# A change to a kernel

A Trainium2 kernel in raw Bass. Each change is traced through the code before it is run; then its result is given, and at the end why.

## The inputs

From the reference program:

~~~python
kernel_name = 'mk_adaln_ffn_d2_seqx_r8_a4fa26'
~~~

The reference program's inputs, by name, type and shape:

~~~text
x: float32 [4, 256, 128]
cond_1024: float32 [4, 128]
L0_cond_w_q: float32 [128, 128]
L0_cond_b_q: float32 [128]
L0_cond_w_k: float32 [128, 128]
L0_cond_b_k: float32 [128]
L0_cond_w_v: float32 [128, 128]
L0_cond_b_v: float32 [128]
L0_cond_w_o: float32 [128, 128]
L0_cond_b_o: float32 [128]
L0_cond_w_f1: float32 [128, 512]
L0_cond_b_f1: float32 [512]
L0_cond_w_f2: float32 [512, 128]
L0_cond_b_f2: float32 [128]
L0_cond_w_ada: float32 [128, 768]
L0_cond_b_ada: float32 [768]
L0_ffn_gate_w: float32 [64, 128]
L0_ffn_gate_bias: float32 [64]
L0_ffn_We_gate: float32 [64, 128, 64]
L0_ffn_We_up: float32 [64, 128, 64]
L0_ffn_We_down: float32 [64, 64, 128]
L0_ffn_Ws_gate: float32 [128, 64]
L0_ffn_Ws_up: float32 [128, 64]
L0_ffn_Ws_down: float32 [64, 128]
L1_cond_base_up: float32 [128, 128]
L1_cond_base_down: float32 [128, 128]
L1_cond_ln_gamma: float32 [128]
L1_cond_ln_beta: float32 [128]
L1_cond_W1: float32 [128, 128]
L1_cond_bias1: float32 [128]
L1_cond_W2: float32 [128, 4096]
L1_cond_bias2: float32 [4096]
L1_ffn_w_gate: float32 [384, 128]
L1_ffn_w_up: float32 [384, 128]
L1_ffn_w_down: float32 [128, 384]
~~~

## The kernel

This version passes the check below. Parts that the changes do not touch are left out, as marked.

~~~python
import math
from contextlib import ExitStack
import numpy as np
import concourse.bass as bass
from concourse import mybir
F32 = mybir.dt.float32
F32R = mybir.dt.float32r
I32 = mybir.dt.int32
ALU = mybir.AluOpType
ACT = mybir.ActivationFunctionType
X = mybir.AxisListType.X
EPS = 1e-7
MAX_TANH = float(np.float32(1.0 - 1e-5))
A_MAX = math.atanh(MAX_TANH)
# ... lines 15 to 21 left out
def program(nc, a, out, cw_dram):
    x_d = a["x"].rearrange("b s d -> (b s) d")
    B, S, D = a["x"].shape
    TOK = B * S
    P = 128
    NT = TOK // P
    TB = S // P
    NH, HD = 16, D // 16
    C_HEAD = _beta(HD / 2, 0.5) / _beta(D / 2, 0.5)
    FF = a["L0_cond_w_f1"].shape[1]
    KF = FF // P
    NE = a["L0_ffn_gate_w"].shape[0]
# ... lines 34 to 37 left out
    R = 8
# ... lines 39 to 41 left out
    HALF = 512
    PAIRS = NE // 2
    RING = 4
# ... lines 45 to 48 left out
    with ctx:
# ... lines 50 to 52 left out
        def sem(name):
            if name not in sems:
                sems[name] = ctx.enter_context(nc.semaphore(name))
            return sems[name]
        PS = ctx.enter_context(nc.psum_tensor("PS", [P, 8, HALF], F32))
# ... lines 58 to 68 left out
        w_o = sb("w_o", [P, D])
# ... lines 70 to 85 left out
        bias2 = sb("bias2", [P, 4, R])
# ... lines 87 to 95 left out
        uT = sb("uT", [P, TOK])
        xT = sb("xT", [P, TOK])
        SQ = sb("SQ", [P, 3 * NT * D])
        qkv = sb("qkv", [P, 3, NT, D])
        BIG1 = sb("BIG1", [P, 2, NT * NH * 4 * HD])
        BIG2 = sb("BIG2", [P, NT * NH * 32])
        pexp = sb("pexp", [P, 4, 2 * HALF])
        qkT = sb("qkT", [P, 2, 2, 4, S], F32R)
        oT_sb = sb("oT_sb", [P, 2, S])
        o_acc = sb("o_acc", [P, NT, NH, 9])
        st = sb("st", [P, 64, NT])
        nh = sb("nh", [P, 4, 3 * NT * NH + 3 * NT])
        ar, wv, x1, tmp = (pexp[:, i, :].rearrange("p (t d) -> p t d", t=NT) for i in range(4))
        w2 = BIG2[:, :]
        qs = BIG1[:, 0, :].rearrange("p (t h c d) -> p t h c d", t=NT, h=NH, c=4)
        ks = BIG1[:, 1, :].rearrange("p (t h c d) -> p t h c d", t=NT, h=NH, c=4)
        vs = BIG2[:, :].rearrange("p (t h c) -> p t h c", t=NT, h=NH)
        f1 = BIG1[:, 0, :].rearrange("p (t n) -> p t n", t=NT)
        f1T = BIG1[:, 1, :].rearrange("p (k n) -> p k n", k=KF)
        ringw = BIG1[:, 0, 0:RING * 3 * P].rearrange("p (s k n) -> p s k n", s=RING, k=3)
        ringc = BIG1[:, 1, :].rearrange("p (s n) -> p s n", s=RING)
        sil = SQ[:, 0:2 * HALF].rearrange("p (s n) -> p s n", s=2)
        tb = SQ[:, 2 * HALF:4 * HALF].rearrange("p (s n) -> p s n", s=2)
        hb = SQ[:, 4 * HALF:6 * HALF].rearrange("p (s n) -> p s n", s=2)
        hsplit = qkT[:, :, :, :, :].rearrange("p a b g n -> p (a b g n)")\
            .rearrange("p (s c n) -> p s c n", s=4, c=2)
        hTs = sb("hTs", [P, 2, TOK], F32R)
        wsplit = sb("wsplit", [P, WS, 3, 2, P], F32R)
# ... lines 124 to 129 stand in the diff
        cst = sb("cst", [B, 16])
        cT = sb("cT", [P, B])
        hcT = sb("hcT", [P, B])
        nhf = nh[:, :, :].rearrange("p a n -> p (a n)")
        low = nhf[:, 0:HALF].rearrange("p (k b r) -> p k b r", k=4, b=B)
        lowT = nhf[:, HALF:2 * HALF].rearrange("p (k n) -> p k n", k=4)
        oaf = o_acc[:, :, :, :].rearrange("p t h c -> p (t h c)")
        down_e = oaf[:, 0:HALF].rearrange("p (b n) -> p b n", b=B)
        up_e = oaf[:, HALF:2 * HALF].rearrange("p (b n) -> p b n", b=B)
        gateF = BIG1[:, 0, 0:MI * TOK].rearrange("p (m n) -> p m n", m=MI)
        upF = BIG1[:, 1, 0:MI * TOK].rearrange("p (m n) -> p m n", m=MI)
        sgF = SQ[:, :].rearrange("p (m n) -> p m n", m=MI)
        g2F = qkv[:, :, :, :].rearrange("p a t d -> p a (t d)")
        x1T = xc[:, :, :].rearrange("p t d -> p (t d)")
        midT = ar[:, :, :].rearrange("p t d -> p (t d)")
# ... lines 145 to 147 left out
        res = ar
# ... lines 149 to 153 left out
        def flat(t):
            return t[:, :, :].rearrange("p t d -> p (t d)")
        def over_d(v, n=NT, d=D):
            return v.unsqueeze(2).to_broadcast([P, n, d])
        def ada_of(i):
            return ada[:, :, i * D:(i + 1) * D].unsqueeze(2).to_broadcast([P, B, TB, D])
# ... lines 160 to 165 left out
        HT = 4
        W = HT * NH
        def qk_parts(n, k):
            tiles = slice(HT * n, HT * n + HT)
            v = qkv[:, k, tiles, :].rearrange("p t (h d) -> p (t h) d", d=HD).unsqueeze(2).to_broadcast([P, W, 2, HD])
            parts = (qs, ks)[k][:, tiles, :, :, :].rearrange("p t h c d -> p (t h) c d")
# ... lines 172 to 175 left out
        def pair_weights(sp, j, e0):
            for k, name in ((0, "L0_ffn_We_gate"), (1, "L0_ffn_We_up")):
                sp.dma_start(ringw[:, j, k, :].rearrange("p (e f) -> p e f", e=2),
                             a[name][bass.ds(e0, 2)].rearrange("e h f -> h e f")).then_inc(sem(f"w_loaded{j}"), 16)
            sp.dma_start(ringw[:, j, 2, :],
                         a["L0_ffn_We_down"][bass.ds(e0, 2)].rearrange("e f h -> (e f) h"))\
                .then_inc(sem(f"w_loaded{j}"), 16)
        def pair_mix(sp, j, e0):
            for k in range(2):
                sp.dma_start(ringc[64 * k:64 * k + 64, j, :],
                             cw_dram[bass.ds(e0 + k, 1), :].to_broadcast([64, TOK]))\
                    .then_inc(sem(f"mix_loaded{j}"), 16)
        @block.sync
        def _(sp):
            def load(dst, src, s):
                sp.dma_start(dst, src).then_inc(sem(s), 16)
            def row(name):
# ... lines 193 to 195 left out
            load(ln_g[:, :], row("L1_cond_ln_gamma").to_broadcast([B, D]), "ld_cond")
            load(ln_b[:, :], row("L1_cond_ln_beta").to_broadcast([B, D]), "ld_cond")
            load(b_ada[:, :], row("L0_cond_b_ada"), "ld_bada")
            load(w_ada[:, :], a["L0_cond_w_ada"], "ld_ada")
            for i, k in enumerate("qkv"):
                load(w_qkv[:, i, :], a[f"L0_cond_w_{k}"], "ld_qkv")
                load(b_qkv[:, i, :], row(f"L0_cond_b_{k}").to_broadcast([P, D]), "ld_bqkv")
            load(w1[:, :], a["L1_cond_W1"], "ld_w1")
            sp.dma_start(bias1[:, :], a["L1_cond_bias1"].rearrange("(n a) -> n a", a=1),
                         allow_slow_non_contiguous=True).then_inc(sem("ld_w1"), 16)
            load(bias2[:, :, :], a["L1_cond_bias2"].rearrange("(k d r) -> d k r", k=4, r=R), "ld_b2")
            load(base_down[:, :], a["L1_cond_base_down"], "ld_b2")
# ... lines 208 to 212 left out
            load(w_o[:, :], a["L0_cond_w_o"], "ld_o")
            load(b_o[:, :], row("L0_cond_b_o").to_broadcast([P, D]), "ld_o")
            load(w_f1[:, :], a["L0_cond_w_f1"], "ld_f1")
            load(b_f1[:, :], row("L0_cond_b_f1").to_broadcast([P, FF]), "ld_f1")
            load(w_f2[:, :, :], a["L0_cond_w_f2"].rearrange("(k p) n -> p k n", p=P), "ld_f2")
            load(b_f2[:, :], row("L0_cond_b_f2").to_broadcast([P, D]), "ld_f2")
            load(gate_b[:, :], row("L0_ffn_gate_bias").to_broadcast([P, NE]), "ld_gb")
            load(ws_gate[:, :], a["L0_ffn_Ws_gate"], "ld_sh")
            load(ws_up[:, :], a["L0_ffn_Ws_up"], "ld_sh")
            load(ws_down[:, :], a["L0_ffn_Ws_down"], "ld_sh")
            sp.wait_ge(sem("values_mm"), B * NH // 4)
            load(w2, a["L1_cond_W2"], "ld_w2")
# ... lines 225 to 235 stand in the diff
                    pair_weights(sp, j, 2 * (RING * (it + 1) + j))
                    sp.wait_ge(sem("h_done"), 2 * (RING * it + j + 1))
                    pair_mix(sp, j, 2 * (RING * (it + 1) + j))
            out_t = out.rearrange("b s d -> (b s) d").rearrange("(t p) d -> p t d", p=P)
            for n in range(2):
                sp.wait_ge(sem("res_ready"), n + 1)
                sp.dma_start(out_t[:, 4 * n:4 * n + 4, :], res[:, 4 * n:4 * n + 4, :]).then_inc(sem("stored"), 16)
            sp.wait_ge(sem("stored"), 32)
        @block.gpsimd
        def _(pool):
# ... lines 246 to 259 left out
            G.memset(vs[:, :, :, HD:HD + 1].rearrange("p t h c -> p (t h) c"), 1.0).then_inc(sem("v_ones"), 1)
# ... lines 261 to 272 left out
            G.memset(low, 0.0).then_inc(sem("low_zero"), 1)
# ... lines 274 to 279 left out
            def expert_pair(it, j, peeled=False):
                pool.wait_ge(sem(f"mix_loaded{j}"), 32 * (it + 1))
                for par in range(2):
                    mixed(2 * (RING * it + j) + par, par, j, wait_slot=not (peeled and j == 0))
# ... lines 284 to 290 left out
        def _(pe):
            T = nc.tensor
# ... lines 293 to 300 left out
            T.transpose(PS[:, 5, 0:B], cond[:, :], ident[0:B, 0:B]).then_inc(sem("condT_mm"), 1)
# ... lines 302 to 314 left out
            T.transpose(PS[:, 5, P:P + NE], gate_w[:, :], ident[0:NE, 0:NE]).then_inc(sem("bup_mm"), 1)
            def transposed(src, ready, n, done, count=1):
                pe.wait_ge(sem(ready), count * (n + 1))
                for t in range(4 * n, 4 * n + 4):
                    m = T.transpose(PS[:, n, (t % 4) * P:(t % 4 + 1) * P], src[:, t, :], ident[:, :])
                m.then_inc(sem(done), 1)
# ... lines 321 to 336 left out
            def qk_transposes(n):
                t, src = n // 2, (qs, ks)[n % 2]
                pe.wait_ge(sem("qks_ready"), 2 * (t // HT) + n % 2 + 1)
# ... lines 340 to 347 left out
            NU = NH // 2
# ... lines 349 to 374 left out
            def o_transposes(grp):
                pe.wait_ge(sem("oT_copied"), grp + 1)
                if grp >= 1:
                    pe.wait_ge(sem("o_copied"), grp)
                for i in range(TB):
                    m = T.transpose(PS[:, 7, (grp % 2) * S + i * P:(grp % 2) * S + (i + 1) * P],
# ... lines 381 to 391 left out
            NGRP = B * NU // 2
            for grp in range(NGRP):
                scores(2 * grp)
                if grp + 4 < NGRP:
# ... lines 396 to 400 left out
                scores(2 * grp + 1)
                if grp >= 1:
                    values(grp - 1)
# ... lines 404 to 419 stand in the diff
            pe.wait_ge(sem("ld_w1"), 32)
            T.matmul(PS[:, 4, 16:16 + B], w1[:, :], cT[:, :], start=True, stop=True).then_inc(sem("hc_mm"), 1)
            pe.wait_ge(sem("wq_a"), 9)
            for i in range(9):
                m = T.transpose(PS[:, 5 + i // 4, (i % 4) * P:(i % 4 + 1) * P], q_w[:, i, :], ident[:, :])
# ... lines 425 to 428 left out
            w2v = w2.rearrange("p (k d r) -> p k d r", k=4, r=R)
            for k in range(4):
                for r in range(R):
                    m = T.matmul(PS[:, 5, :].rearrange("p (k b r) -> p k b r", k=4, b=B)[:, k, :, r],
                                 w2v[:, k, :, r], hcT[:, :], start=True, stop=True)
            m.then_inc(sem("low_mm"), 1)
            pe.wait_ge(sem("low_ready"), 1)
            for k in range(4):
                m = T.transpose(PS[:, 6, k * P:(k + 1) * P], low[:, k, :, :].rearrange("p b r -> p (b r)"),
# ... lines 438 to 440 left out
            for b in range(B):
                r0 = 32 * b
                T.matmul(PS[:, 4 + b, 0:P], lowT[r0:r0 + R, 2, :], lowT[r0:r0 + R, 3, :], start=True, stop=True)
                m = T.matmul(PS[:, 4 + b, P:2 * P], lowT[r0:r0 + R, 1, :], lowT[r0:r0 + R, 0, :],
# ... lines 445 to 457 left out
            def f2(t):
                if t % 2 == 0:
                    pe.wait_ge(sem("f1T_ready"), t // 2 + 1)
                else:
                    pe.wait_ge(sem("f1T_odd"), t // 2 + 1)
# ... lines 463 to 468 left out
            for t in range(NT):
                pe.wait_ge(sem("f1_raw"), t + 1)
                for k in range(KF):
                    m = T.transpose(PS[:, (t + 4) % 8, k * P:(k + 1) * P], f1[:, t, k * P:(k + 1) * P], ident[:, :])
# ... lines 473 to 479 left out
            for t in range(NT):
                if t % 4 == 0:
                    pe.wait_ge(sem("hT_ready"), t // 4 + 1)
                m = T.matmul(PS[:, 4, t * NE:(t + 1) * NE], hT[:, t * P:(t + 1) * P], gate_wT[:, :],
# ... lines 484 to 486 left out
            for par in range(2):
                tok = slice(par * HALF, (par + 1) * HALF)
                T.matmul(PS[0:64, par, :], ws_gate[:, :], hT[:, tok], start=True, stop=True).then_inc(sem("gate_mm"), 1)
                T.matmul(PS[0:64, 2 + par, :], ws_up[:, :], hT[:, tok], start=True, stop=True)\
                    .then_inc(sem("up_mm"), 1)
            pe.wait_ge(sem("cw_ready"), 1)
# ... lines 493 to 499 stand in the diff
                    m = T.matmul(dst, w[:, cw_, 0:n], x[:, cx, :], start=(start and i == 0), stop=(stop and i == 2),
                                 skip_group_check=skip)
                return m
            def gate_up(q, par, j, first=False):
                x = hTs[:, :, par * HALF:(par + 1) * HALF]
# ... lines 505 to 512 left out
            for par in range(2):
                pe.wait_ge(sem("shared_done"), par + 1)
                T.matmul(PS[:, 4 + par, :], ws_down[:, :], hb[0:64, par, :], start=True, stop=False,
# ... lines 516 to 573 left out
            for m in range(MI):
                pe.wait_ge(sem("oq_ready"), m + 1)
                for t in range(NT):
                    mm = T.matmul(PS[:, t // 4, (t % 4) * P:(t % 4 + 1) * P], gateF[:, m, t * P:(t + 1) * P],
# ... lines 578 to 581 left out
        def _(act):
            A = nc.scalar
            def copy_out(dst, bank, mm, value, done):
                act.wait_ge(sem(mm), value)
                A.activation(dst, PS[:, bank, :], ACT.Copy).then_inc(sem(done), 1)
            def tile_squares(src, region, row, done, bias=None, ready=None):
                for t in range(NT):
                    if ready:
                        act.wait_ge(sem(ready[0]), ready[1] + t)
                    kw = {} if bias is None else {"bias": st[:, bias, t:t + 1]}
                    A.activation(SQ[:, region * TOK + t * D:region * TOK + (t + 1) * D], src[:, t, :], ACT.Square,
                                 accum_out=st[:, row, t:t + 1], **kw).then_inc(sem(done), 1)
# ... lines 594 to 596 left out
            A.activation(condT[:, :], PS[:, 5, 0:B], ACT.Copy).then_inc(sem("condT_ready"), 1)
            def norm_parts(k, src):
                act.wait_ge(sem("mean_ready"), k + 1)
                tile_squares(src, 1, 2, "sqc_ready", bias=1)
# ... lines 601 to 612 stand in the diff
            norm_parts(0, xt)
            act.wait_ge(sem("ada_mm"), 1)
            A.activation(ada[:, :, 0:2 * D], PS[:, 2:4, :].rearrange("p a (b n) -> p (a b) n", b=2), ACT.Copy)\
                .then_inc(sem("ada_ready"), 1)
            act.wait_ge(sem("bup_mm"), 1)
            A.activation(base_upT[:, :], PS[:, 5, 0:P], ACT.Copy).then_inc(sem("bup_ready"), 1)
            A.activation(gate_wT[:, :], PS[:, 5, P:P + NE], ACT.Copy).then_inc(sem("bup_ready"), 1)
            for n in range(2):
                copy_out(uT[:, n * HALF:(n + 1) * HALF], n, "u1T_mm", n + 1, "u1T_ready")
            normed(0)
            act.wait_ge(sem("nu_read"), 1)
            for t in range(NT):
                act.wait_ge(sem("qkv_raw"), t + 1)
                A.activation(SQ[:, :].rearrange("p (k t d) -> p k t d", k=3, t=NT)[:, :, t, :], qkv[:, :, t, :],
                             ACT.Square).then_inc(sem("sqh_ready"), 1)
            for k in range(2):
                act.wait_ge(sem("qk_scaled"), k + 1)
                v, hi, lo = qk_parts(0, k)
                A.activation(hi.bitcast(F32R), v, ACT.Copy).then_inc(sem("qk_high"), 1)
# ... lines 632 to 645 stand in the diff
                tile_squares(wv, 1, 19, "sqwv_ready")
                if k == 0:
                    act.wait_ge(sem("wqT_mm"), 1)
                    A.activation(q_wT[:, :, :].rearrange("p k n -> p (k n)"),
                                 PS[:, 5:8, :].rearrange("p a n -> p (a n)")[:, 0:9 * P], ACT.Copy)\
                        .then_inc(sem("wqT_ready"), 1)
                act.wait_ge(sem("na_ready"), k + 1)
                A.activation(st[:, 24, :], st[:, 23, :], ACT.Tanh).then_inc(sem("tanh_ready"), 1)
            for n in range(2):
                copy_out(uT[:, n * HALF:(n + 1) * HALF], n, "ohT_mm", n + 1, "ohT_ready")
            act.wait_ge(sem("cT_mm"), 1)
            A.activation(cT[:, :], PS[:, 4, 0:B], ACT.Copy).then_inc(sem("cT_ready"), 1)
            act.wait_ge(sem("hc_mm"), 1)
            A.activation(hcT[:, :], PS[:, 4, 16:16 + B], ACT.Gelu, bias=bias1[:, 0:1]).then_inc(sem("hcT_ready"), 1)
# ... lines 660 to 662 left out
            for n in range(2):
                copy_out(uT[:, n * HALF:(n + 1) * HALF], n, "u2T_mm", n + 1, "u2T_ready")
            normed(1)
            for t in range(NT):
# ... lines 667 to 671 left out
                A.activation(SQ[:, TOK + t % 2 * FF:TOK + (t % 2 + 1) * FF], f1[:, t, :], ACT.Square,
                             accum_out=st[:, 40, t:t + 1]).then_inc(sem("sqf_ready"), 1)
                if t % 2 == 0:
                    act.wait_ge(sem("f1T_mm"), t + 1)
                    A.activation(f1T[:, :, t * P:(t + 1) * P], PS[:, (t + 4) % 8, :].rearrange("p (k n) -> p k n", k=KF),
                                 ACT.Copy).then_inc(sem("f1T_ready"), 1)
            projected(1)
            for j in range(AHEAD):
                act.wait_ge(sem(f"w_loaded{j}"), 48)
                A.activation(wsplit[:, j, :, 0, :], ringw[:, j, :, :], ACT.Copy).then_inc(sem("w_high"), 1)
            for n in range(2):
                copy_out(hT[:, n * HALF:(n + 1) * HALF], n, "hT_mm", n + 1, "hT_ready")
            act.wait_ge(sem("route_mm"), 1)
            A.activation(RT[:, 0:NT * NE], PS[:, 4, :], ACT.Sigmoid).then_inc(sem("logits_read"), 1)
            for n in range(2):
                act.wait_ge(sem("hT_ready"), n + 1)
                A.activation(hTs[:, 0, n * HALF:(n + 1) * HALF], hT[:, n * HALF:(n + 1) * HALF], ACT.Copy)\
                    .then_inc(sem("hTs_high"), 1)
            def silu(q, par, m):
                act.wait_ge(sem("gate_mm"), q + 1)
                A.activation(sil[0:m, par, :], PS[0:m, par, :], ACT.Silu).then_inc(sem("silu_done"), 1)
            def high(r, par, slot, wait_slot=True):
                act.wait_ge(sem("h_done"), r + 1)
                if wait_slot:
                    act.wait_ge(sem("down_mm"), r - 1)
# ... lines 697 to 705 stand in the diff
                act.wait_ge(sem("t_done"), r + 1)
                silu(r + 2, par, P)
            def split_high(p, nj, turn, wait_slot=True):
# ... lines 709 to 711 left out
                A.activation(wsplit[:, nj, :, 0, :], ringw[:, nj, :, :], ACT.Copy).then_inc(sem("w_high"), 1)
            def expert_units(it, first=False, last=False):
                for k in range(STEP):
# ... lines 715 to 718 left out
                    if k % 2 == 1 and not (last and j >= RING - AHEAD):
                        split_high(RING * it + j, (j + AHEAD) % RING, it + 1 + (j + AHEAD) // RING,
# ... lines 721 to 727 left out
            for n in range(2):
                act.wait_ge(sem("mid_mm"), n + 1)
                A.activation(midT[:, n * HALF:(n + 1) * HALF], PS[:, n, :], ACT.Gelu).then_inc(sem("mid_ready"), 1)
# ... lines 731 to 737 left out
            rounded(cq[:, HALF:TOK], cF[:, HALF:TOK], 0).then_inc(sem("cr_ready"), 1)
# ... lines 739 to 752 left out
            A.activation(sig_round[:, :], magic[:, :], ACT.Sigmoid).then_inc(sem("sig_table"), 1)
# ... lines 754 to 775 left out
        def _(dve):
            V = nc.vector
            steps = [0]
            def step(ins):
                steps[0] += 1
                ins.then_inc(sem("dve_step"), 1)
                dve.wait_ge(sem("dve_step"), steps[0])
            def go(ins):
                steps[0] += 1
                ins.then_inc(sem("dve_step"), 1)
            def settle():
                dve.wait_ge(sem("dve_step"), steps[0])
            def tell(ins, name, value):
                ins.then_inc(sem(name), 1)
                dve.wait_ge(sem(name), value)
            def rsqrt_guess(y, s):
                step(V.tensor_scalar(y.bitcast(I32), s.bitcast(I32), -0.5, RSQRT_GUESS, ALU.mult, ALU.add))
            def rsqrt_newton(y, s, t):
                step(V.tensor_tensor(t, y, y, ALU.mult))
                step(V.scalar_tensor_tensor(t, t, -0.5, s, ALU.mult, ALU.mult))
                step(V.scalar_tensor_tensor(y, t, 1.5, y, ALU.add, ALU.mult))
            def rsqrt(y, s, t):
                rsqrt_guess(y, s)
                for _ in range(3):
                    rsqrt_newton(y, s, t)
            def clamp_factor(r, n2, t, most=1.0):
# ... lines 802 to 807 stand in the diff
                tell(V.tensor_scalar(s[:, 1, :], s[:, 1, :], -1.0 / D, None, ALU.mult), "mean_ready", k + 1)
                dve.wait_ge(sem("sqx_ready"), NT * (k + 1))
                step(V.tensor_scalar(s[:, 3, :], s[:, 0, :], EPS * EPS, None, ALU.max))
# ... lines 811 to 814 left out
                step(V.reciprocal(s[:, 8, :], s[:, 7, :]))
                tell(V.scalar_tensor_tensor(s[:, 9, :], s[:, 6, :], 1.0, s[:, 8, :], ALU.add, ALU.mult),
                     "ratio_ready", k + 1)
                step(V.tensor_tensor(s[:, 11, :], s[:, 6, :], s[:, 6, :], ALU.mult))
                step(V.tensor_scalar(s[:, 12, :], s[:, 11, :], 1.0 / 15, None, ALU.mult))
                for c in (13, 11, 9, 7, 5, 3):
# ... lines 821 to 826 stand in the diff
                step(V.tensor_tensor(s[:, 12, :], s[:, 12, :], s[:, 13, :], ALU.mult))
                step(V.tensor_tensor(s[:, 10, :], s[:, 10, :], s[:, 12, :], ALU.add))
                step(V.tensor_tensor(s[:, 11, :], s[:, 10, :], s[:, 10, :], ALU.mult))
# ... lines 830 to 834 left out
                for t in range(NT):
                    go(V.tensor_scalar(u[:, t, :], src[:, t, :], s[:, 1, t:t + 1], s[:, 12, t:t + 1],
# ... lines 837 to 840 left out
                for n in range(2):
                    b = slice(2 * n, 2 * n + 2)
                    tell(V.tensor_tensor(by_batch(u)[:, b], by_batch(u)[:, b], ada_of(shift)[:, b], ALU.add),
                         f"u{k + 1}_ready", n + 1)
            def norm_clamp(k):
                dve.wait_ge(sem("squ_ready"), k + 1)
                tell(V.tensor_reduce(st[:, 15, :], SQ[:, 0:TOK].rearrange("p (t d) -> p t d", t=NT), X, ALU.add),
                     "nu_read", k + 1)
                clamp_factor(st[:, 14, :], st[:, 15, :], st[:, 16, :])
# ... lines 850 to 866 left out
            def head_norms(n):
                sq, inv, scr = head_stats(n)
                dve.wait_ge(sem("sqh_ready"), HT * (n + 1))
# ... lines 870 to 904 left out
            for k in range(2):
                tell(scaled(0, k), "qk_scaled", k + 1)
            for k in range(2):
                dve.wait_ge(sem("qk_high"), k + 1)
                v, hi, lo = qk_parts(0, k)
                tell(V.tensor_tensor(lo.bitcast(F32R), v, hi, ALU.subtract), "qks_ready", k + 1)
            def qkT_copy(n):
                b, i, k = n // (2 * TB), n // 2 % TB, n % 2
                dve.wait_ge(sem("qkT_mm"), n + 1)
                if n % (2 * TB) == 0 and b >= 2:
                    dve.wait_ge(sem("scores_mm"), NH // 2 * (b - 1))
                V.tensor_copy(qkT[:, b % 2, k, :, i * P:(i + 1) * P],
                              PS[:, qkT_bank(n), :].rearrange("p (g n) -> p g n", g=4)).then_inc(sem("qkT_ready"), 1)
            NU = NH // 2
            def o_copy(grp):
                b, g = grp // 4, grp % 4
                dve.wait_ge(sem("o_mm"), grp + 1)
                for i in range(TB):
                    m = V.tensor_copy(o_acc[:, b * TB + i, 4 * g:4 * g + 4, :],
                                      PS[:, 7, (grp % 2) * S + i * P:(grp % 2) * S + (i + 1) * P]
                                      .rearrange("p (h c) -> p h c", h=4)[:, :, 0:HD + 1])
                m.then_inc(sem("o_copied"), 1)
            for n in range(2 * TB):
# ... lines 928 to 933 stand in the diff
                    dve.wait_ge(sem("ld_cond"), 48)
                    step(V.tensor_reduce(cst[:, 0:1], cond[:, :], X, ALU.add))
                    step(V.tensor_scalar(cst[:, 1:2], cst[:, 0:1], 1.0 / D, None, ALU.mult))
                elif part == 1:
                    step(V.tensor_scalar(c_cond[:, :], cond[:, :], cst[:, 1:2], None, ALU.subtract))
                    step(V.tensor_tensor(csq[:, :], c_cond[:, :], c_cond[:, :], ALU.mult))
                elif part == 2:
                    step(V.tensor_reduce(cst[:, 2:3], csq[:, :], X, ALU.add))
                    step(V.tensor_scalar(v, cst[:, 2:3], 1.0 / D, 1e-5, ALU.mult, ALU.add))
                    rsqrt_guess(y, v)
                elif part <= 5:
                    rsqrt_newton(y, v, t)
                elif part == 6:
                    step(V.scalar_tensor_tensor(c_cond[:, :], c_cond[:, :], y, ln_g[:, :], ALU.mult, ALU.mult))
                else:
                    tell(V.tensor_tensor(c_cond[:, :], c_cond[:, :], ln_b[:, :], ALU.add), "ccond_ready", 1)
# ... lines 950 to 954 left out
            for grp in range(NGRP):
                if grp + 4 < NGRP:
# ... lines 957 to 963 left out
                elif grp == 1:
                    head_factors(1)
                elif grp <= 3:
# ... lines 967 to 998 stand in the diff
                for t in range(NT):
                    if t % 4 == 0:
                        dve.wait_ge(sem(mm), t // 4 + 1)
# ... lines 1002 to 1014 stand in the diff
                V.tensor_tensor(down_e[:, :, :], PS[:, 4:8, 0:P],
                                base_down[:, :].unsqueeze(1).to_broadcast([P, B, D]), ALU.add)\
                    .then_inc(sem("eff_ready"), 1)
                V.tensor_tensor(up_e[:, :, :], PS[:, 4:8, P:2 * P],
                                base_upT[:, :].unsqueeze(1).to_broadcast([P, B, D]), ALU.add)\
                    .then_inc(sem("eff_ready"), 1)
            def gyro(k, src, gate, dst):
                s = st
# ... lines 1023 to 1025 left out
                tell(V.tensor_tensor(by_batch(wv), by_batch(ar), ada_of(gate), ALU.mult), "wv_ready", k + 1)
                step(V.tensor_tensor(tmp[:, :, :], src[:, :, :], wv[:, :, :], ALU.mult))
                go(V.tensor_reduce(s[:, 17, :], tmp[:, :, :], X, ALU.add))
                go(V.tensor_scalar(s[:, 28, :], s[:, 0, :], -1.0, 1.0, ALU.mult, ALU.add))
# ... lines 1030 to 1032 left out
                step(V.tensor_scalar(both, both, EPS * EPS, None, ALU.max))
                rsqrt(s[:, 20:22, :], both, s[:, 32:34, :])
                go(V.tensor_scalar(s[:, 22, :], s[:, 20, :], A_MAX, 1.0, ALU.mult, ALU.min))
                step(V.tensor_tensor(s[:, 23, :], s[:, 19, :], s[:, 21, :], ALU.mult))
                step(V.tensor_tensor(s[:, 23, :], s[:, 23, :], s[:, 22, :], ALU.mult))
                tell(V.tensor_scalar(s[:, 23, :], s[:, 23, :], EPS, None, ALU.max), "na_ready", k + 1)
                step(V.reciprocal(s[:, 25, :], s[:, 23, :]))
                step(V.tensor_tensor(s[:, 22, :], s[:, 22, :], s[:, 25, :], ALU.mult))
                dve.wait_ge(sem("tanh_ready"), k + 1)
                go(V.tensor_tensor(s[:, 26, :], s[:, 24, :], s[:, 24, :], ALU.mult))
                step(V.tensor_tensor(s[:, 22, :], s[:, 22, :], s[:, 24, :], ALU.mult))
                step(V.tensor_tensor(s[:, 25, :], s[:, 22, :], s[:, 17, :], ALU.mult))
                go(V.tensor_tensor(s[:, 29, :], s[:, 26, :], s[:, 0, :], ALU.mult))
                step(V.tensor_scalar(s[:, 25, :], s[:, 25, :], 2.0, 1.0, ALU.mult, ALU.add))
                go(V.tensor_tensor(s[:, 28, :], s[:, 28, :], s[:, 22, :], ALU.mult))
                go(V.tensor_tensor(s[:, 27, :], s[:, 25, :], s[:, 26, :], ALU.add))
                step(V.tensor_tensor(s[:, 29, :], s[:, 29, :], s[:, 25, :], ALU.add))
                step(V.tensor_scalar(s[:, 29, :], s[:, 29, :], EPS, None, ALU.max))
                step(V.reciprocal(s[:, 25, :], s[:, 29, :]))
                go(V.tensor_tensor(s[:, 27, :], s[:, 27, :], s[:, 25, :], ALU.mult))
                step(V.tensor_tensor(s[:, 28, :], s[:, 28, :], s[:, 25, :], ALU.mult))
                for t in range(NT):
                    go(V.tensor_scalar(tmp[:, t, :], src[:, t, :], s[:, 27, t:t + 1], None, ALU.mult))
                settle()
                for t in range(NT):
                    V.scalar_tensor_tensor(dst[:, t, :], wv[:, t, :], s[:, 28, t:t + 1], tmp[:, t, :],
                                           ALU.mult, ALU.add).then_inc(sem(f"sum{k}_ready"), 1)
# ... lines 1060 to 1066 stand in the diff
            dve.wait_ge(sem("ld_f1"), 32)
            def f1T_odd(t):
                dve.wait_ge(sem("f1T_mm"), t + 1)
                V.tensor_copy(f1T[:, :, t * P:(t + 1) * P], PS[:, (t + 4) % 8, :].rearrange("p (k n) -> p k n", k=KF))\
                    .then_inc(sem("f1T_odd"), 1)
            for t in range(NT):
# ... lines 1073 to 1080 stand in the diff
            project("f2_mm", 4, b_f2, "ld_f2", st[:, 14, :])
            gyro(1, x1, G2, hmoe)
            for j in range(AHEAD):
# ... lines 1084 to 1088 left out
            NTE = NT * NE
            prob = RT[:, 0:NTE]
            biased = RT[:, NTE:2 * NTE]
            step(V.tensor_tensor(biased.rearrange("p (t e) -> p t e", t=NT), prob.rearrange("p (t e) -> p t e", t=NT),
                                 gate_b[:, :].unsqueeze(1).to_broadcast([P, NT, NE]), ALU.add))
# ... lines 1094 to 1097 left out
            go(V.tensor_tensor(a1, grp[:, :, 0:4], grp[:, :, 4:8], ALU.max))
            step(V.tensor_tensor(b1, grp[:, :, 0:4], grp[:, :, 4:8], ALU.min))
            for w in (2, 1):
                t1 = RT[:, 4 * NTE:4 * NTE + G8 * w].rearrange("p (g e) -> p g e", e=w)
                go(V.tensor_tensor(t1, a1[:, :, 0:w], a1[:, :, w:2 * w], ALU.min))
                go(V.tensor_tensor(b1[:, :, 0:w], b1[:, :, 0:w], b1[:, :, w:2 * w], ALU.max))
# ... lines 1104 to 1152 left out
            V.memset(st[:, 42, :], 0.0).then_inc(sem("t_done"), 2)
# ... lines 1154 to 1215 left out
            integers(cq[:, 0:HALF], cq[:, 0:HALF]).then_inc(sem("cq_ready"), 1)
            dve.wait_ge(sem("cr_ready"), 1)
            integers(cq[:, HALF:TOK], cq[:, HALF:TOK]).then_inc(sem("cq_ready"), 1)
# ... lines 1219 to 1288 left out
    cw = nc.dram_tensor("cw_dram", (inputs["L0_ffn_gate_w"].shape[0], shape[0] * shape[1]),
                        _mybir.dt.float32, kind="Internal").ap()
# ... lines 1291 to 1293 left out
~~~

## The check

Each version is built for the chip and then run in the instruction-level simulator with its race detector on. The run must end, and the outputs must be finite and agree with the reference within bounds. A version can fail by a data race, a semaphore race, a deadlock, NaN or inf, wrong values, a read of memory that it has not written, or a refusal by the build. The simulator fills memory that was never written with NaN and refuses most reads of bytes that still belong to an earlier tile. The race detector takes semaphore waits and drains, with what follows from them, as order. Queue order serves between TensorE's matmuls and transposes, except in the row-tile case below; on another engine it does not order a compute instruction's write after an earlier compute instruction's read, whatever the distance. It also counts as data races, when nothing orders them, two engines on one PSUM bank and 32-partition quadrant, reads included; two matmuls from different row tiles of one tiling mode into one bank and quadrant; and two Pool instructions in which different Q7 cores both read or both write the same 16 partitions, the cores being counted from each operand's start partition. A wait on an engine's compute instruction covers its earlier compute instructions. Most reads of SBUF or PSUM bytes last written under another tensor's name are refused, padding included.

## Change 1, to the kernel above

~~~diff
--- before.py
+++ after.py
@@ -124,6 +124,7 @@
         hmoe = u
         hT = uT
         cwT = ada[0:NE, :, :].rearrange("p b n -> p (b n)")[:, 0:TOK]
+        ohs = qkv[:, 0, :, :].rearrange("p t (h d) -> p (t h) d", d=HD)
         RT = qkv[:, :, :, :].rearrange("p a t d -> p (a t d)")
         c_cond = sb("c_cond", [B, D])
         csq = sb("csq", [B, D])
@@ -225,11 +226,13 @@
             sp.wait_ge(sem("f2_mm"), 2)
             for j in range(RING):
                 pair_weights(sp, j, 2 * j)
-            sp.wait_ge(sem("cwT_ready"), 1)
-            sp.dma_start(cw_dram, cwT[:, :]).then_inc(sem("cw_stored"), 16)
-            sp.wait_ge(sem("cw_stored"), 16)
+            sp.wait_ge(sem("cwT_ready"), 2)
+            sp.dma_start(cw_dram[0:2 * RING, :], cwT[0:2 * RING, :]).then_inc(sem("cw_first"), 16)
+            sp.dma_start(cw_dram[2 * RING:NE, :], cwT[2 * RING:NE, :]).then_inc(sem("cw_stored"), 16)
+            sp.wait_ge(sem("cw_first"), 16)
             for j in range(RING):
                 pair_mix(sp, j, 2 * j)
+            sp.wait_ge(sem("cw_stored"), 16)
             with sp.Fori(0, PAIRS // RING - 1) as it:
                 for j in range(RING):
                     sp.wait_ge(sem("w_split"), RING * it + j + 1)
@@ -404,16 +407,17 @@
             values(NGRP - 1)
             o_transposes(NGRP - 2)
             o_transposes(NGRP - 1)
-            for n in range(2):
-                transposed(u, "oh_ready", n, "ohT_mm")
             pe.wait_ge(sem("ld_o"), 32)
-            for t in range(NT):
-                if t % 4 == 0:
-                    pe.wait_ge(sem("ohT_ready"), t // 4 + 1)
-                m = T.matmul(PS[:, 2 + t // 4, (t % 4) * P:(t % 4 + 1) * P], uT[:, t * P:(t + 1) * P], w_o[:, :],
-                             start=True, stop=True)
-                if t % 4 == 3:
-                    m.then_inc(sem("wo_mm"), 1)
+            def wo(n):
+                pe.wait_ge(sem("ohT_ready"), n + 1)
+                for t in range(HT * n, HT * n + HT):
+                    m = T.matmul(PS[:, 2 + n, (t % 4) * P:(t % 4 + 1) * P], uT[:, t * P:(t + 1) * P], w_o[:, :],
+                                 start=True, stop=True)
+                m.then_inc(sem("wo_mm"), 1)
+            transposed(u, "oh_ready", 0, "ohT_mm")
+            wo(0)
+            transposed(u, "oh_ready", 1, "ohT_mm")
+            wo(1)
             pe.wait_ge(sem("ccond_ready"), 1)
             T.transpose(PS[:, 4, 0:B], c_cond[:, :], ident[0:B, 0:B]).then_inc(sem("cT_mm"), 1)
             pe.wait_ge(sem("cT_ready"), 1)
@@ -493,7 +497,8 @@
             for t in range(NT):
                 m = T.transpose(PS[0:NE, 6 + t // 4, (t % 4) * P:(t % 4 + 1) * P],
                                 tmp[:, :, 0:NE][:, t, :], ident[:, :])
-            m.then_inc(sem("cwT_mm"), 1)
+                if t % 4 == 3:
+                    m.then_inc(sem("cwT_mm"), 1)
             pe.wait_ge(sem("logits_read"), 1)
             def three_pass(dst, w, x, n, start, stop, skip=False):
                 for i, (cw_, cx) in enumerate(((0, 0), (0, 1), (1, 0))):
@@ -601,12 +606,12 @@
                 if k == 0:
                     for n in range(2):
                         copy_out(xT[:, n * HALF:(n + 1) * HALF], 6 + n, "xT_mm", n + 1, "xT_ready")
+                act.wait_ge(sem("ratio_ready"), k + 1)
+                A.activation(st[:, 10, :], st[:, 9, :], ACT.Ln).then_inc(sem("ln_ready"), 1)
                 if k == 1:
                     act.wait_ge(sem("lowT_mm"), 1)
                     A.activation(lowT[:, :, :].rearrange("p k n -> p (k n)"), PS[:, 6, :], ACT.Copy)\
                         .then_inc(sem("lowT_ready"), 1)
-                act.wait_ge(sem("ratio_ready"), k + 1)
-                A.activation(st[:, 10, :], st[:, 9, :], ACT.Ln).then_inc(sem("ln_ready"), 1)
             def normed(k):
                 act.wait_ge(sem(f"u{k + 1}_ready"), 2)
                 A.activation(SQ[:, 0:TOK], flat(u), ACT.Square).then_inc(sem("squ_ready"), 1)
@@ -632,14 +637,20 @@
             for b in range(B):
                 act.wait_ge(sem("ada2_mm"), b + 1)
                 A.activation(ada[:, b, 2 * D:6 * D], PS[:, ADA_BANKS[b], :], ACT.Copy).then_inc(sem("ada2_ready"), 1)
+            def head_squares(n):
+                act.wait_ge(sem("on_ready"), n + 1)
+                A.activation(SQ[:, n * HALF:(n + 1) * HALF],
+                             ohs[:, n * W:(n + 1) * W, :].rearrange("p n d -> p (n d)"), ACT.Square)\
+                    .then_inc(sem("sqo_ready"), 1)
             for n in range(B * NH // 2):
                 act.wait_ge(sem("scores_mm"), n + 1)
                 if n >= 4:
                     act.wait_ge(sem("values_mm"), (n - 4) // 2 + 1)
                 A.activation(pexp[:, n % 4, :], PS[:, 2 * (n % 2):2 * (n % 2) + 2, :].rearrange("p a n -> p (a n)"),
                              ACT.Exp, scale=1.0 / math.sqrt(HD)).then_inc(sem("exp_done"), 1)
-            act.wait_ge(sem("on_ready"), 1)
-            A.activation(SQ[:, 0:TOK], flat(ar), ACT.Square).then_inc(sem("sqo_ready"), 1)
+                if n == B * NH // 2 - 10:
+                    head_squares(0)
+            head_squares(1)
             def projected(k):
                 tile_squares(ar, 0, 18, "sqar_ready", ready=("ar_ready", NT * k + 1))
                 act.wait_ge(sem("wv_ready"), k + 1)
@@ -697,9 +708,10 @@
                 A.activation(hsplit[:, slot, 0, :], hb[:, par, :], ACT.Copy).then_inc(sem("hi_done"), 1)
             silu(0, 0, 64)
             silu(1, 1, 64)
-            act.wait_ge(sem("cwT_mm"), 1)
-            A.activation(cwT[:, :], PS[0:NE, 6:8, :].rearrange("p a n -> p (a n)"), ACT.Copy)\
-                .then_inc(sem("cwT_ready"), 1)
+            for n in range(2):
+                act.wait_ge(sem("cwT_mm"), n + 1)
+                A.activation(cwT[:, n * HALF:(n + 1) * HALF], PS[0:NE, 6 + n, :], ACT.Copy)\
+                    .then_inc(sem("cwT_ready"), 1)
             UNITS = 2 * PAIRS
             STEP = 8
             def silu_routed(r, par):
@@ -802,6 +814,13 @@
                 step(V.tensor_scalar(n2, n2, EPS * EPS, None, ALU.max))
                 rsqrt(r, n2, t)
                 step(V.tensor_scalar(r, r, A_MAX, most, ALU.mult, ALU.min))
+            def low_bias():
+                dve.wait_ge(sem("low_mm"), 1)
+                dve.wait_ge(sem("low_zero"), 1)
+                dve.wait_ge(sem("ld_b2"), 32)
+                tell(V.tensor_tensor(low[:, :, :, 0:R],
+                                     PS[:, 5, :].rearrange("p (k b r) -> p k b r", k=4, b=B)[:, :, :, 0:R],
+                                     bias2[:, :, :].unsqueeze(2).to_broadcast([P, 4, B, R]), ALU.add), "low_ready", 1)
             def hyper_norm(k, src, shift, scale1):
                 s = st
                 step(V.tensor_reduce(s[:, 1, :], src[:, :, :], X, ALU.add))
@@ -821,6 +840,8 @@
                     step(V.scalar_tensor_tensor(s[:, 12, :], s[:, 12, :], 1.0 / c, s[:, 11, :], ALU.add, ALU.mult))
                 step(V.tensor_scalar(s[:, 12, :], s[:, 12, :], 1.0, None, ALU.add))
                 step(V.tensor_scalar(s[:, 13, :], s[:, 6, :], 0.25, None, ALU.is_lt))
+                if k == 1:
+                    low_bias()
                 dve.wait_ge(sem("ln_ready"), k + 1)
                 step(V.scalar_tensor_tensor(s[:, 10, :], s[:, 10, :], 0.5, s[:, 4, :], ALU.mult, ALU.mult))
                 step(V.tensor_tensor(s[:, 12, :], s[:, 12, :], s[:, 10, :], ALU.subtract))
@@ -928,6 +949,36 @@
                 qkT_copy(n)
             v_scaled(0)
             NGRP = B * NU // 2
+            def head_outputs(n, part):
+                h = slice(n * W, (n + 1) * W)
+                tiles = slice(HT * n, HT * n + HT)
+                rs, n2, fh, sc = (nh[:, i, h] for i in range(4))
+                oh = ohs[:, h, :]
+                oa = o_acc[:, tiles, :, :].rearrange("p t h c -> p (t h) c")
+                if part == 0:
+                    dve.wait_ge(sem("o_copied"), NGRP // 2 * (n + 1))
+                    step(V.reciprocal(rs, oa[:, :, HD:HD + 1].rearrange("p n c -> p (n c)")))
+                    tell(V.tensor_tensor(oh, oa[:, :, 0:HD], rs.unsqueeze(2).to_broadcast([P, W, HD]), ALU.mult),
+                         "on_ready", n + 1)
+                elif part == 1:
+                    dve.wait_ge(sem("sqo_ready"), n + 1)
+                    step(V.tensor_reduce(n2, SQ[:, n * HALF:(n + 1) * HALF].rearrange("p (n d) -> p n d", d=HD),
+                                         X, ALU.add))
+                    go(V.tensor_copy(rs, n2))
+                    step(V.tensor_scalar(n2, n2, EPS * EPS, None, ALU.max))
+                    rsqrt_guess(fh, n2)
+                elif part <= 4:
+                    rsqrt_newton(fh, n2, sc)
+                elif part == 5:
+                    step(V.tensor_scalar(fh, fh, A_MAX, 1.0, ALU.mult, ALU.min))
+                    step(V.tensor_scalar(fh, fh, 1.0 / C_HEAD, None, ALU.mult))
+                    tell(V.tensor_tensor(u[:, tiles, :].rearrange("p t (h d) -> p (t h) d", d=HD), oh,
+                                         fh.unsqueeze(2).to_broadcast([P, W, HD]), ALU.mult), "oh_ready", n + 1)
+                else:
+                    step(V.tensor_tensor(sc, fh, fh, ALU.mult))
+                    step(V.tensor_tensor(sc, sc, rs, ALU.mult))
+                    step(V.tensor_reduce(st[:, 15, tiles], sc.rearrange("p (t h) -> p t h", h=NH), X, ALU.add))
+            HEAD_PARTS = 7
             def cond_norm(part):
                 y, v, t = cst[:, 4:5], cst[:, 3:4], cst[:, 5:6]
                 if part == 0:
@@ -967,32 +1018,16 @@
                     split_qk(1, grp - 2)
                 elif grp == 4:
                     v_scaled(1)
-                elif grp >= NGRP - 8:
-                    cond_norm(grp - (NGRP - 8))
+                if grp >= NGRP - 12 and grp < NGRP - 4:
+                    cond_norm(grp - (NGRP - 12))
+                if grp >= NGRP - HEAD_PARTS:
+                    head_outputs(0, grp - (NGRP - HEAD_PARTS))
             oT_copy(NGRP - 1)
             o_copy(NGRP - 2)
             o_copy(NGRP - 1)
             dve.wait_ge(sem("o_copied"), NGRP)
-            TH = NT * NH
-            rs, oh = nh[:, 0, 0:TH], ar[:, :, :].rearrange("p t (h d) -> p (t h) d", d=HD)
-            oa = o_acc[:, :, :, :].rearrange("p t h c -> p (t h) c")
-            step(V.reciprocal(rs, oa[:, :, HD:HD + 1].rearrange("p n c -> p (n c)")))
-            tell(V.tensor_tensor(oh, oa[:, :, 0:HD], rs.unsqueeze(2).to_broadcast([P, TH, HD]), ALU.mult),
-                 "on_ready", 1)
-            n2, fh, sc = nh[:, 1, 0:TH], nh[:, 2, 0:TH], nh[:, 3, 0:TH]
-            dve.wait_ge(sem("sqo_ready"), 1)
-            step(V.tensor_reduce(n2, SQ[:, 0:TOK].rearrange("p (n d) -> p n d", d=HD), X, ALU.add))
-            step(V.tensor_copy(rs, n2))
-            clamp_factor(fh, n2, sc)
-            step(V.tensor_scalar(fh, fh, 1.0 / C_HEAD, None, ALU.mult))
-            for n in range(2):
-                h = slice(n * TH // 2, (n + 1) * TH // 2)
-                tell(V.tensor_tensor(u[:, 4 * n:4 * n + 4, :].rearrange("p t (h d) -> p (t h) d", d=HD), oh[:, h, :],
-                                     fh[:, h].unsqueeze(2).to_broadcast([P, TH // 2, HD]), ALU.mult),
-                     "oh_ready", n + 1)
-            step(V.tensor_tensor(sc, fh, fh, ALU.mult))
-            step(V.tensor_tensor(sc, sc, rs, ALU.mult))
-            step(V.tensor_reduce(st[:, 15, :], sc.rearrange("p (t h) -> p t h", h=NH), X, ALU.add))
+            for part in range(HEAD_PARTS):
+                head_outputs(1, part)
             clamp_factor(st[:, 14, :], st[:, 15, :], st[:, 16, :])
             def project(mm, bank, bias, load_sem, factor):
                 dve.wait_ge(sem(load_sem), 32)
@@ -1002,13 +1037,6 @@
                     V.scalar_tensor_tensor(ar[:, t, :], PS[:, bank + t // 4, (t % 4) * P:(t % 4 + 1) * P],
                                            factor[:, t:t + 1], bias[:, :], ALU.mult, ALU.add)\
                         .then_inc(sem("ar_ready"), 1)
-            def low_bias():
-                dve.wait_ge(sem("low_mm"), 1)
-                dve.wait_ge(sem("low_zero"), 1)
-                dve.wait_ge(sem("ld_b2"), 32)
-                tell(V.tensor_tensor(low[:, :, :, 0:R],
-                                     PS[:, 5, :].rearrange("p (k b r) -> p k b r", k=4, b=B)[:, :, :, 0:R],
-                                     bias2[:, :, :].unsqueeze(2).to_broadcast([P, 4, B, R]), ALU.add), "low_ready", 1)
             def effective():
                 dve.wait_ge(sem("eff_mm"), 1)
                 dve.wait_ge(sem("bup_ready"), 2)
@@ -1060,7 +1088,6 @@
                 dve.wait_ge(sem(f"sum{k}_ready"), NT)
             project("wo_mm", 2, b_o, "ld_o", st[:, 14, :])
             gyro(0, xt, G1, x1)
-            low_bias()
             hyper_norm(1, x1, SH2, SC2)
             effective()
             norm_clamp(1)
@@ -1073,8 +1100,8 @@
                 dve.wait_ge(sem("f1_mm"), t + 1)
                 V.scalar_tensor_tensor(f1[:, t, :], PS[:, (t + 4) % 8, :], st[:, 14, t:t + 1], b_f1[:, :],
                                        ALU.mult, ALU.add).then_inc(sem("f1_raw"), 1)
-                if t % 2 == 0 and t >= 2:
-                    f1T_odd(t - 1)
+                if t >= NT - 3:
+                    f1T_odd(2 * (t - (NT - 3)) + 1)
             f1T_odd(NT - 1)
             dve.wait_ge(sem("sqf_ready"), NT)
             clamp_factor(st[:, 14, :], st[:, 40, :], st[:, 16, :])
~~~

### Trace

1. The hunks in order.
 - `ohs`: a new view of `qkv[:, 0]`, [P, 128, 8].
 - Sync: `cwT` goes out in two DMAs (`cw_first`, `cw_stored`), waiting `cwT_ready` 2.
 - PE: `wo(n)` is interleaved with the `oh` transposes, banks 0 to 3, sems `ohT_ready`, `wo_mm`.
 - PE: `cwT_mm` now increments twice.
 - ACT: the `Ln` moves before the `lowT` copy.
 - ACT: `head_squares(n)` into `SQ` halves, the first after exp 22.
 - ACT: `cwT` copied in halves from banks 6 and 7.
 - DVE: `low_bias` moves into `hyper_norm(1)`.
 - DVE: `head_outputs(n, part)` on `nh`, `ohs`, `u`, `st[:, 15]`, replacing the single block after attention.
 - DVE: `cond_norm` runs at groups 4 to 11.
 - DVE: `f1T_odd` runs at t = 5, 6, 7 and after the loop.

2. Constants: `base_down` and `ada` cover B batches; `PS[:, 4:8, 0:P]` against `[P, B, D]` gives B = 4. `u` in 8 tiles gives NT = 8, TB = 2, S = 256. NU = 8, NGRP = 16, W = 64, TOK = 1024. Exp runs n = 0..31.

3. Does `ohs` overwrite q values still needed? Its first write is part 0 at group 16 - 7 = 9. The split of the second half runs on groups 2 and 3. `qk_transposes(8)` waits `qks_ready` 3 and n = 9 waits 4, and `qkT_copy(12)`, made from group 8's turn, waits `qkT_mm` 13. The q and k parts are therefore finished before group 9. ACT's squares of `qkv` were waited for through `sqh_ready`. `ohs` bytes are written before `head_squares(0)` by `tell(..., "on_ready", 1)`. This alias closes.

4. Does ACT at n = 22 deadlock with DVE? Part 0 needs `o_copied` 8. The tail calls `oT_copy(15)`, `o_copy(14)`, `o_copy(15)`, so the left-out loop lines must cover `o_copy(grp - 2)`; at group 9 that is `o_copy(7)`, giving 8, exactly batches 0 and 1, tiles 0 to 3. Part 1 at group 10 waits `sqo_ready` 1, which needs exp 22, which needs `scores(22)` (first in PE trip 11) and `values_mm` 18 // 2 + 1 = 10, issued in PE trip 10. PE trip 10 needs DVE copies that come before part 1 in group 10. The cycle does not form on the printed lines.

5. Second half: `head_squares(1)` needs `on_ready` 2, from `o_copied` 16, from `o_transposes(15)`, which PE issues before `transposed(u, "oh_ready", 0, ...)`. ACT then copies `ohT` and PE runs `wo(0)`. No wait looks backward.

6. PE now may find `oh_ready` 1 at group 14, while late exps read banks 0 to 3. Could `transposed(0)` collide in bank 0? `values(NGRP - 1)` consumes exps 30 and 31 and stands earlier on PE, so the exps are complete. `wo(0)` writes bank 2 and `wo(1)` bank 3. DVE's `project` reads bank 2 only after `wo_mm` 1. ACT writes `uT` half 1 and `wo(0)` reads half 0; these are disjoint.

7. Now the inside of `head_outputs`, in which `rs, n2, fh, sc` are `nh[:, i, 0:64]` for n = 0. Part 0: `step` on the reciprocal, then `tell`; both wait. Part 1:
 `step(V.tensor_reduce(n2, ...))` waits for completion.
 `go(V.tensor_copy(rs, n2))` reads `n2` and increments `dve_step`, but `go` has no wait.
 `step(V.tensor_scalar(n2, n2, EPS * EPS, None, ALU.max))` writes the same `n2`.
 Question: does anything order that write after the copy's read? `step` increments and waits after its own instruction is issued, so its `wait_ge` protects only what follows. No `settle()` stands between. The removed block had `step(V.tensor_copy(rs, n2))`, whose wait is what disappeared. The check's terms say queue order on an engine other than TensorE does not order a write after an earlier read. The Trainium skill's VectorE page describes a DRAIN between ops, but calls it a start-to-start gap and not a data-visibility fence, so it supplies no semaphore order. The bytes are identical: `nh[:, 1, 0:64]` read by the copy and written by the max.

8. Is a similar `go` tolerated elsewhere? In `gyro`, `go(... s[:, 22, :], s[:, 20, :] ...)` is followed by writes to row 23, and `go(s[:, 26] = s[:, 24]^2)` by a write to row 22. In each of the printed pairs the instruction that follows writes a row that the `go` does not read. The pattern in part 1 is different from those.

9. `rs` itself: part 0's `tell` covers the multiply that reads `rs`, so overwriting it is ordered. Parts 2 to 6 use `step`. Part 6 reduces into `st[:, 15, 0:4]` and `4:8`; both finish before `clamp_factor`.

10. `cond_norm` at groups 4 to 11 gives parts 0 to 7, all covered, with `ld_cond` waited in part 0. `low_bias` precedes `ln_ready`; ACT's `Ln` now precedes the `lowT` wait, so the order agrees: `low_ready` feeds PE, then `lowT_mm`.

11. `f1T_odd` trips: t = 5, 6, 7 give 1, 3, 5, then 7; all four odd tiles appear in order. The PE lines that interleave `f2` are left out, so nothing is claimed there.

12. cw store: `pair_mix(j, 2j)` for j = 0..3 reads rows 0 to 7, which `cw_first` holds; 16 is awaited first. The loop reads rows from 8 on after `cw_stored` 16. `cwT_mm` 1 covers bank 6 and 2 covers bank 7, so ACT reads bank 6 while PE writes bank 7.

13. Weighing: the moves and aliases close where printed. The unordered write of `n2` after the copy's read in part 1 is certain on every schedule, occurs first at group 10 and again for n = 1. Values would probably be right in practice, but the race detector counts it. The forecast is a data race on SBUF.

Verdict before the run: it fails with a data race (chance of passing: 6 in 100).

### Result

The version passed the check.

## Why change 1 passed

A near version was refused by the build:

~~~text
ValueError: Cannot broadcast partition dimension for SBTensorHandle or PSumTensorHandle
  line 1315, in kernel: program(nc, aps, out, cw)
  line 189, in program: @block.sync
  line 231, in _: pair_mix(sp, j, 2 * j, cwT)
  line 187, in pair_mix: src[bass.ds(e0 + k, 1), :].to_broadcast([64, TOK]))\
~~~

From that version to this one:

~~~diff
--- before.py
+++ after.py
@@ -182,8 +182,8 @@
                          a["L0_ffn_We_down"][bass.ds(e0, 2)].rearrange("e f h -> (e f) h"))\
                 .then_inc(sem(f"w_loaded{j}"), 16)
-        def pair_mix(sp, j, e0, src=cw_dram):
+        def pair_mix(sp, j, e0):
             for k in range(2):
                 sp.dma_start(ringc[64 * k:64 * k + 64, j, :],
-                             src[bass.ds(e0 + k, 1), :].to_broadcast([64, TOK]))\
+                             cw_dram[bass.ds(e0 + k, 1), :].to_broadcast([64, TOK]))\
                     .then_inc(sem(f"mix_loaded{j}"), 16)
         @block.sync
@@ -227,9 +227,10 @@
             for j in range(RING):
                 pair_weights(sp, j, 2 * j)
-            sp.wait_ge(sem("cwT_ready"), 1)
+            sp.wait_ge(sem("cwT_ready"), 2)
+            sp.dma_start(cw_dram[0:2 * RING, :], cwT[0:2 * RING, :]).then_inc(sem("cw_first"), 16)
+            sp.dma_start(cw_dram[2 * RING:NE, :], cwT[2 * RING:NE, :]).then_inc(sem("cw_stored"), 16)
+            sp.wait_ge(sem("cw_first"), 16)
             for j in range(RING):
-                pair_mix(sp, j, 2 * j, cwT)
-                if j == 0:
-                    sp.dma_start(cw_dram, cwT[:, :]).then_inc(sem("cw_stored"), 16)
+                pair_mix(sp, j, 2 * j)
             sp.wait_ge(sem("cw_stored"), 16)
             with sp.Fori(0, PAIRS // RING - 1) as it:
@@ -497,5 +498,6 @@
                 m = T.transpose(PS[0:NE, 6 + t // 4, (t % 4) * P:(t % 4 + 1) * P],
                                 tmp[:, :, 0:NE][:, t, :], ident[:, :])
-            m.then_inc(sem("cwT_mm"), 1)
+                if t % 4 == 3:
+                    m.then_inc(sem("cwT_mm"), 1)
             pe.wait_ge(sem("logits_read"), 1)
             def three_pass(dst, w, x, n, start, stop, skip=False):
@@ -707,7 +709,8 @@
             silu(0, 0, 64)
             silu(1, 1, 64)
-            act.wait_ge(sem("cwT_mm"), 1)
-            A.activation(cwT[:, :], PS[0:NE, 6:8, :].rearrange("p a n -> p (a n)"), ACT.Copy)\
-                .then_inc(sem("cwT_ready"), 1)
+            for n in range(2):
+                act.wait_ge(sem("cwT_mm"), n + 1)
+                A.activation(cwT[:, n * HALF:(n + 1) * HALF], PS[0:NE, 6 + n, :], ACT.Copy)\
+                    .then_inc(sem("cwT_ready"), 1)
             UNITS = 2 * PAIRS
             STEP = 8
~~~

The place most exposed is the DVE pair in part 1: `go(V.tensor_copy(rs, n2))`, then `step(V.tensor_scalar(n2, n2, EPS * EPS, None, ALU.max))`, with no wait between them. The run reported no race there. Under the check's text a queue does not order such a write after a read, and nothing printed says why no race was reported. The Trainium skill's VectorE page draws the next op as starting after the last input is consumed, but adds that a next op that is not held starts earlier, so the drawing does not prove this pair safe; the page measures stale data only for reads after writes.

The near version's refusal concerns the mix rows. It called `pair_mix(sp, j, 2 * j, cwT)`, so `.to_broadcast([64, TOK])` spread one SBUF partition over 64, and the builder answered "Cannot broadcast partition dimension". That rule comes from the message. This version keeps `cw_dram[bass.ds(e0 + k, 1), :]` as source, in DRAM.

The round trip then needs order. `cwT_ready` 2 covers both halves of `cwT`. The first store carries rows 0 to 7, and j = 0..3 reads 2j and 2j + 1, so 0 to 7, after `cw_first` 16. The loop starts at row 8, after `cw_stored` 16. Each store has its own semaphore, so 16 means its data landed, as the skill's DMA page requires.

The trace in hindsight. The forecast was wrong. Step 7 found the missing wait between `go(V.tensor_copy(rs, n2))` and the `max` into `n2`, and that wait is indeed absent. Step 13 went wrong: it took a reported race as certain on every schedule, from the check's sentence alone, and the detector reported none for these two adjacent DVE ops over the same 64 columns. Step 7 cited the DRAIN only as failing to be a visibility fence, which concerns a read after a write; here a write follows a read. The page gives no measurement of that case, and nothing in it tells what the detector reports. Step 13 itself granted that values would probably be right, so the 6 in 100 rested on the detector alone.

Step 3 closes the alias partly by an indirect route: PE transposes read `qs` and `ks`, not `qkv`, and show only through their waits on `qks_ready` that the splits are done. The direct reason is that the q tiles which part 0 at group 9 writes were last read by the first half's split before the loop, and those reads were waited for through `tell` and `qk_high`. It also placed `qkT_copy(12)` in a turn whose lines are not printed.

Step 12 is sound. It closes the store and the row reads correctly, but does not mention that the source had to stay in DRAM.

To carry over. When a `.to_broadcast` over partitions is fed from on-chip data, check that its source is a DRAM access pattern, then check by row number that each read waits for the store that wrote it. When a wait between two adjacent DVE ops is removed, look both for read-after-write, which the VectorE page measures as stale, and for write-after-read, which by the check's text the queue does not order either, though this pair did not fail here.
